# A change to a kernel

A Trainium2 kernel in Tile for eight cores. Each change is traced through the code before it is run; then its result is given, and at the end why.

## The reference

~~~python
import numpy as np
import jax
import jax.numpy as jnp
def _softmax(x, axis=-1):
    return jax.nn.softmax(x, axis=axis)
def _gelu(x):
    return jax.nn.gelu(x, approximate=True)
def _silu(x):
    return jax.nn.silu(x)
def _sigmoid(x):
    return jax.nn.sigmoid(x)
def _layernorm(x, axis=-1, eps=1e-05):
    m = jnp.mean(x, axis=axis, keepdims=True)
    v = jnp.var(x, axis=axis, keepdims=True)
    return (x - m) / jnp.sqrt(v + eps)
def _scatter_add(tgt, idx, src, axis=0):
    return tgt.at[idx].add(src)
def _segment_sum(src, seg, n):
    return jax.ops.segment_sum(src, seg, n)
kernel_name = 'mk_macaron_d1_jaxref_r4_12f82f'
def setup_float32(seed: int=0):
    np.random.seed(seed)
    _w = jnp.asarray
    def _L0_attn_setup():
        import jax, jax.numpy as jnp
        import numpy as np
        import math
        B, T, E, H = (4, 512, 256, 16)
        D = E // H
        rng = jax.random.key(0)
        k1, k2, k3, k4, k5 = jax.random.split(rng, 5)
        scale_w = 1.0 / math.sqrt(E)
        return {'query': jax.random.normal(k1, (B, T, E), jnp.float32), 'key': jax.random.normal(k2, (B, T, E), jnp.float32), 'value': jax.random.normal(k3, (B, T, E), jnp.float32), 'in_proj_weight': jax.random.normal(k4, (3 * E, E), jnp.float32) * scale_w, 'out_proj_weight': jax.random.normal(k5, (E, E), jnp.float32) * scale_w}
    _L0_attn_in = _L0_attn_setup()
    def _L0_ffn_setup():
        import jax, jax.numpy as jnp
        import numpy as np
        E = 8
        K = 2
        D = 256
        B, N = (4, 1024)
        DC = 128
        key = jax.random.key(0)
        ks = jax.random.split(key, 6)
        x = jax.random.normal(ks[0], (B, N, D), jnp.float32)
        cond = jax.random.normal(ks[1], (B, N, DC), jnp.float32)
        mask = jnp.ones((B, N), jnp.float32)
        W_shared = jax.random.normal(ks[2], (D, D), jnp.float32) * 0.02
        W_expert = jax.random.normal(ks[3], (D, D), jnp.float32) * 0.02
        W_gate = jax.random.normal(ks[4], (D, E - 1), jnp.float32) * 0.02
        bias = jnp.zeros((D,), jnp.float32)
        return dict(x=x, cond=cond, mask=mask, W_shared=W_shared, W_expert=W_expert, W_gate=W_gate, bias=bias)
    _L0_ffn_in = _L0_ffn_setup()
    _d = {'L0_attn_query': _L0_attn_in['query'], 'L0_attn_key': _L0_attn_in['key'], 'L0_attn_value': _L0_attn_in['value'], 'L0_attn_in_proj_weight': _L0_attn_in['in_proj_weight'], 'L0_attn_out_proj_weight': _L0_attn_in['out_proj_weight'], 'L0_ffn_cond': _L0_ffn_in['cond'], 'L0_ffn_mask': _L0_ffn_in['mask'], 'L0_ffn_W_shared': _L0_ffn_in['W_shared'], 'L0_ffn_W_expert': _L0_ffn_in['W_expert'], 'L0_ffn_W_gate': _L0_ffn_in['W_gate'], 'L0_ffn_bias': _L0_ffn_in['bias']}
    _x0 = _d['L0_attn_query']
    _d['L0_attn_query'] = jax.random.normal(jax.random.fold_in(jax.random.key(0), 1), (8, 1024, 256), dtype=_x0.dtype)
    del _x0
    return _d
def reference_float32(L0_attn_query, L0_attn_key, L0_attn_value, L0_attn_in_proj_weight, L0_attn_out_proj_weight, L0_ffn_cond, L0_ffn_mask, L0_ffn_W_shared, L0_ffn_W_expert, L0_ffn_W_gate, L0_ffn_bias):
    def _L0_attn_ref(query, key, value, in_proj_weight, out_proj_weight):
        import jax, jax.numpy as jnp
        import numpy as np
        import math
        B, T, E, H = (4, 512, 256, 16)
        D = E // H
        b, t, e = query.shape
        qkv = jnp.einsum('bte,fe->btf', query, in_proj_weight).reshape(b, t, 3, H, D)
        q = jnp.transpose(qkv[:, :, 0], (0, 2, 1, 3))
        k = jnp.transpose(qkv[:, :, 1], (0, 2, 1, 3))
        v = jnp.transpose(qkv[:, :, 2], (0, 2, 1, 3))
        q = q / math.sqrt(D)
        scores = jnp.einsum('bhqd,bhkd->bhqk', q, k)
        pos = jnp.arange(t)
        causal = pos[:, None] >= pos[None, :]
        scores = jnp.where(causal[None, None], scores, jnp.float32(-jnp.inf))
        attn = jax.nn.softmax(scores, axis=-1)
        out = jnp.einsum('bhqk,bhkd->bhqd', attn, v)
        out = jnp.transpose(out, (0, 2, 1, 3)).reshape(b, t, e)
        out = jnp.einsum('bte,fe->btf', out, out_proj_weight)
        return out
    def _L0_ffn_ref(x, cond, mask, W_shared, W_expert, W_gate, bias):
        import jax, jax.numpy as jnp
        import numpy as np
        E = 8
        K = 2
        D = 256
        B, N = (4, 1024)
        DC = 128
        b, n, d = x.shape
        T = b * n
        xf = x.reshape(T, d)
        scores = jax.nn.softmax(xf @ W_gate, axis=-1)
        expert_weights, _ = jax.lax.top_k(scores, K)
        expert_weights = expert_weights / expert_weights.sum(-1, keepdims=True)
        expert_indices = (jnp.arange(T * K) % E).reshape(T, K)
        te = expert_indices.reshape(-1)
        w = expert_weights.reshape(-1)
        capacity = K * T // E
        order = jnp.argsort(te, stable=True)
        sorted_e = te[order]
        hist = jnp.bincount(te, length=E)
        starts = jnp.concatenate([jnp.zeros((1,), hist.dtype), jnp.cumsum(hist)[:-1]])
        pos = jnp.arange(T * K) - starts[sorted_e]
        valid = pos < capacity
        dest = jnp.where(valid, sorted_e * capacity + pos, E * capacity)
        tok = order // K
        gathered = jnp.zeros((E * capacity + 1, d), x.dtype).at[dest].set(xf[tok])
        gathered = gathered[:-1]
        y = gathered @ W_expert.T
        contrib = w[order][:, None] * y[jnp.minimum(dest, E * capacity - 1)]
        moe_out = jnp.zeros((T, d), x.dtype).at[tok].add(jnp.where(valid[:, None], contrib, 0.0))
        shared = xf @ W_shared.T
        out = (shared + moe_out + bias).reshape(b, n, d)
        return out
    x = L0_attn_query
    x = x + 0.5 * _L0_ffn_ref(_layernorm(x, axis=-1), L0_ffn_cond, L0_ffn_mask, L0_ffn_W_shared, L0_ffn_W_expert, L0_ffn_W_gate, L0_ffn_bias)
    x = x + _L0_attn_ref(_layernorm(x, axis=-1), L0_attn_key, L0_attn_value, L0_attn_in_proj_weight, L0_attn_out_proj_weight)
    x = x + 0.5 * _L0_ffn_ref(_layernorm(x, axis=-1), L0_ffn_cond, L0_ffn_mask, L0_ffn_W_shared, L0_ffn_W_expert, L0_ffn_W_gate, L0_ffn_bias)
    return x
_drawn_inputs = setup_float32
def setup_float32(seed=0):
    import zlib
    import numpy as np
    out = dict(_drawn_inputs(seed))
    spreads = {'L0_ffn_bias': (0.0, 0.1)}
    factors = {}
    for name, (base, spread) in spreads.items():
        noise = np.random.default_rng([zlib.crc32(name.encode()), seed]).standard_normal(out[name].shape)
        drawn = base * np.exp(spread * noise) if base else spread * noise
        out[name] = jnp.asarray(drawn.astype(out[name].dtype))
    for name, factor in factors.items():
        out[name] = (out[name] * factor).astype(out[name].dtype)
    return out
def setup_inputs():
    return {k: jnp.asarray(v).astype(jnp.bfloat16) for k, v in setup_float32(0).items()}
def reference(**inputs):
    out = reference_float32(**{k: v.astype(jnp.float32) for k, v in inputs.items()})
    return jax.tree.map(lambda v: v.astype(jnp.bfloat16), out)
~~~

## The kernel

This version passes the check below.

~~~python
from concourse import mybir
import concourse.bass as bass
F32 = mybir.dt.float32
BF = mybir.dt.bfloat16
I32 = mybir.dt.int32
U16 = mybir.dt.uint16
ALU = mybir.AluOpType
ACTF = mybir.ActivationFunctionType
AX = mybir.AxisListType
PE = mybir.EngineType.PE
LIMIT = 64.0
SCALE = 0.25
EPS = 1e-5
NT = 8
H = 16
VW = 17
CHECK_AFTER = 5
EARLY = 16
O_BANK = 6
def input_shard_spec():
    return {"L0_attn_query": (("core_a", "core_b", "hbm"), None, None)}
def kernel(tc, ins, outs):
    nc = tc.nc
    x_in = ins["L0_attn_query"]
    out = outs[0]
    with (
        tc.sbuf_pool(name="const", bufs=1) as cp,
        tc.sbuf_pool(name="work", bufs=3) as wp,
        tc.sbuf_pool(name="probs", bufs=12) as pp,
        tc.psum_pool(name="psum", bufs=1) as psp,
    ):
        x_sb = cp.tile([128, NT, 256], BF, name="x_sb")
        xv = x_in[0].rearrange("(t p) e -> p t e", p=128)
        xT = cp.tile([128, 2, NT * 128], BF, name="xT")
        wsT = cp.tile([128, 2, 256], BF, name="wsT")
        weT = cp.tile([128, 2, 256], BF, name="weT")
        wiT = cp.tile([128, 2, 768], BF, name="wiT")
        woT = cp.tile([128, 2, 256], BF, name="woT")
        hb = cp.tile([128, 256], BF, name="hb")
        nc.scalar.dma_start(out=x_sb[:, 0:2, :], in_=xv[:, 0:2, :])
        nc.sync.dma_start_transpose(out=wsT[:], in_=ins["L0_ffn_W_shared"][:, :])
        nc.sync.dma_start_transpose(out=weT[:], in_=ins["L0_ffn_W_expert"][:, :])
        nc.scalar.dma_start(out=hb[:], in_=ins["L0_ffn_bias"].rearrange("(o e) -> o e", o=1).to_broadcast([128, 256]))
        nc.scalar.dma_start(out=x_sb[:, 2:8, :], in_=xv[:, 2:8, :])
        nc.sync.dma_start_transpose(out=wiT[:], in_=ins["L0_attn_in_proj_weight"][:, :])
        nc.sync.dma_start_transpose(out=xT[:, :, 256:1024], in_=x_in[0, 256:1024, :])
        nc.sync.dma_start_transpose(out=woT[:], in_=ins["L0_attn_out_proj_weight"][:, :])
        ident = cp.tile([128, 128], BF, name="ident")
        cofs = cp.tile([128, 128], BF, name="cofs")
        cdia = cp.tile([128, 128], BF, name="cdia")
        nhalf = cp.tile([128, NT], F32, name="nhalf")
        hmask = cp.tile([128, 8], F32, name="hmask")
        parm = cp.tile([128, 2], F32, name="parm")
        pmask = cp.tile([128, 2, 128], BF, name="pmask")
        ones = cp.tile([128, 128], F32, name="ones")
        hb2 = cp.tile([128, 256], BF, name="hb2")
        zz = cp.tile([128, 256], BF, name="zz")
        def constants():
            nc.vector.memset(zz[:], 0.0)
            nc.vector.memset(ident[:], 1.0)
            nc.vector.memset(hmask[:], 1.0)
            nc.vector.memset(cofs[:], -1.0 / 256)
            nc.vector.memset(nhalf[:], -0.5)
            nc.gpsimd.affine_select(out=ident[:], in_=ident[:], pattern=[[-1, 128]], compare_op=ALU.is_equal,
                                    fill=0.0, base=0, channel_multiplier=1)
            nc.gpsimd.affine_select(out=hmask[:], in_=hmask[:], pattern=[[-16, 8]], compare_op=ALU.is_ge,
                                    fill=0.0, base=0, channel_multiplier=1)
            nc.gpsimd.affine_select(out=hmask[:], in_=hmask[:], pattern=[[16, 8]], compare_op=ALU.is_ge,
                                    fill=0.0, base=15, channel_multiplier=-1)
            nc.vector.tensor_tensor(out=cdia[:], in0=ident[:], in1=cofs[:], op=ALU.add)
            nc.vector.tensor_reduce(out=parm[:], in_=hmask[:].rearrange("p (g r) -> p r g", r=2), axis=AX.X, op=ALU.add)
            nc.vector.memset(pmask[:], 1.0)
            for r in range(2):
                nc.vector.tensor_scalar(out=pmask[:, r], in0=pmask[:, r], scalar1=parm[:, r:r + 1], scalar2=None, op0=ALU.mult)
            nc.vector.memset(v_sb[:, :, :, 16:17], 1.0)
            nc.gpsimd.memset(vd[:], 0.0)
        qkT = cp.tile([128, 4, NT * 128], BF, name="qkT")
        qm = cp.tile([128, 2, 2, NT * 128], BF, name="qm")
        v_sb = cp.tile([128, NT, H, VW], BF, name="v_sb")
        vd = cp.tile([128, NT, H // 2, 2, VW], BF, name="vd")
        mabs = cp.tile([128, 4, 128], BF, name="mabs")
        wcT = cp.tile([128, 2, 256], BF, name="wcT")
        ps = psp.tile([128, 8, 512], F32, name="ps")
        o = ps[:, O_BANK, 0:H * VW].rearrange("p (h d) -> p h d", d=VW)
        def warm(k, first=False):
            for r in range(k):
                nc.tensor.matmul(ps[:, O_BANK, 272:512], lhsT=zz[:, 0:128], rhs=zz[:, 0:240], start=(first and r == 0), stop=True,
                                 skip_group_check=True)
        banks = [4, 5, 7]
        turn = [0]
        def scratch(dims, dtype, bank=None):
            if bank is None:
                turn[0] += 1
                bank = banks[turn[0] % len(banks)]
            ap = ps[:, bank, :]
            if dtype == BF:
                ap = ap.bitcast(BF)
            ap = ap[:, 0:dims[0] * (dims[1] if len(dims) > 1 else 1)]
            return ap.rearrange("p (a b) -> p a b", a=dims[0]) if len(dims) > 1 else ap
        def evac(out_ap, in_ap, eng):
            if eng == "s":
                nc.scalar.copy(out_ap, in_ap)
            else:
                nc.vector.tensor_copy(out_ap, in_ap)
        def stats(src, name, bufs=None, half=False):
            st = wp.tile([128, 6], F32, name="st" + name, bufs=bufs)
            mv = wp.tile([128, 2], F32, name="mv" + name, bufs=bufs)
            rs = wp.tile([128, 1], F32, name="rs" + name, bufs=bufs)
            nc.vector.bn_stats(out=st[:], in_=src)
            nc.vector.bn_aggr(out=mv[:], in_=st[:])
            nc.vector.tensor_scalar(out=rs[:], in0=mv[:, 1:2], scalar1=EPS, scalar2=4.0 if half else 1.0, op0=ALU.add, op1=ALU.mult)
            nc.gpsimd.tensor_tensor(out=rs[:], in0=rs[:], in1=nhalf[:, 0:1], op=ALU.pow)
            return mv, rs
        def transposed(src, name, eng, bank=None):
            p = scratch((2, 128), BF, bank)
            for ec in range(2):
                nc.tensor.transpose(p[:, ec, :], src[:, ec * 128:(ec + 1) * 128], ident[:])
            xt = wp.tile([128, 2, 128], BF, name="xt" + name)
            evac(xt[:], p, eng)
            return xt
        def residual(src, name, bufs=None):
            xb = wp.tile([128, 256], F32, name="xb" + name, bufs=bufs)
            nc.gpsimd.tensor_tensor(out=xb[:], in0=src, in1=hb2[:], op=ALU.add)
            return xb
        def ffn_mm(lhs, rs, xb, dst, name, bank=None):
            p = scratch((256,), F32, bank)
            for ec in range(2):
                nc.tensor.matmul(p, lhsT=lhs(ec), rhs=wcT[:, ec, :], start=(ec == 0), stop=(ec == 1))
            nc.vector.scalar_tensor_tensor(out=dst, in0=p, scalar=rs, in1=xb[:], op0=ALU.mult, op1=ALU.add)
        x1_all = cp.tile([128, NT, 256], BF, name="x1_all")
        x1 = [x1_all[:, t, :] for t in range(NT)]
        on_all = cp.tile([128, NT, 256], BF, name="on_all")
        on = [on_all[:, t, :] for t in range(NT)]
        live = {}
        def centre(w, first):
            if first:
                live["pc"] = [scratch((256,), F32) for _ in range(2)]
            for ec in range(2):
                for k in range(2):
                    nc.tensor.matmul(live["pc"][ec], lhsT=(cdia if k == ec else cofs)[:], rhs=w[:, k, :],
                                     start=(first and k == 0), stop=(not first and k == 1), skip_group_check=True)
            if not first:
                nc.scalar.copy(wcT[:, 0], live["pc"][0])
                nc.vector.tensor_copy(wcT[:, 1], live["pc"][1])
        mva = cp.tile([128, NT, 2], F32, name="mva")
        rsa = cp.tile([128, NT, 1], F32, name="rsa")
        def a0(t):
            st = wp.tile([128, 6], F32, name="sta")
            nc.vector.bn_stats(out=st[:], in_=x_sb[:, t, :])
            nc.vector.bn_aggr(out=mva[:, t, :], in_=st[:])
        def a0p(t):
            st = wp.tile([128, 6], F32, name="sta")
            return [lambda: nc.vector.bn_stats(out=st[:], in_=x_sb[:, t, :]),
                    lambda: nc.vector.bn_aggr(out=mva[:, t, :], in_=st[:])]
        def stats_mixed(t, fill):
            st = wp.tile([128, 6], F32, name="stb")
            mv = wp.tile([128, 2], F32, name="mvb")
            rs = wp.tile([128, 1], F32, name="rsb")
            fill = list(fill) + [lambda: None] * 2
            nc.vector.bn_stats(out=st[:], in_=x1[t])
            fill[0]()
            nc.vector.bn_aggr(out=mv[:], in_=st[:])
            fill[1]()
            nc.vector.tensor_scalar(out=rs[:], in0=mv[:, 1:2], scalar1=EPS, scalar2=None, op0=ALU.add)
            for fn in fill[2:]:
                fn()
            nc.gpsimd.tensor_tensor(out=rs[:], in0=rs[:], in1=nhalf[:, 0:1], op=ALU.pow)
            live["b", t] = mv, rs
        def a0s(t, passes=(0, 1)):
            junk = wp.tile([128, 256], BF, name="junk")
            if 0 in passes:
                nc.scalar.activation(out=junk[:], in_=x_sb[:, t, :], func=ACTF.Copy, scale=-1.0 / 256, accum_out=mva[:, t, 0:1])
            if 1 in passes:
                nc.scalar.activation(out=junk[:], in_=x_sb[:, t, :], func=ACTF.Square, bias=mva[:, t, 0:1], accum_out=mva[:, t, 1:2])
        def a1(t0, t1, sums=False):
            s1, s2, o1, o2 = (4.0 / 256, 4 * EPS, ALU.mult, ALU.add) if sums else (EPS, 4.0, ALU.add, ALU.mult)
            nc.vector.tensor_scalar(out=rsa[:, t0:t1], in0=mva[:, t0:t1, 1:2], scalar1=s1, scalar2=s2, op0=o1, op1=o2)
            nc.gpsimd.tensor_tensor(out=rsa[:, t0:t1, 0], in0=rsa[:, t0:t1, 0], in1=nhalf[:, t0:t1], op=ALU.pow)
        def ax(t):
            live["a", t] = rsa[:, t, :], residual(x_sb[:, t, :], "a", 6)
        def a2(t, split=False, bank=None):
            rs, xb = live.pop(("a", t))
            xt = live.pop(("xT", t), None)
            ffn_mm(lambda ec: xt[:, ec, :] if xt is not None else xT[:, ec, t * 128:(t + 1) * 128], rs, xb, x1[t], "a", bank)
            if not split:
                a2b(t)
        def a2b(t):
            live["b", t] = stats(x1[t], "b")
        def a3(t):
            mv, rs = live.pop(("b", t))
            xn = wp.tile([128, 256], BF, name="xn")
            nc.vector.tensor_scalar(out=xn[:], in0=x1[t], scalar1=mv[:, 0:1], scalar2=rs[:], op0=ALU.subtract, op1=ALU.mult)
            live["n", t] = xn
        def b1(t, bank=None):
            live["nT", t] = transposed(live.pop(("n", t)), "b", "s", bank)
        def project(t, qk, p):
            xt = live["nT", t]
            for c in range(2):
                for ec in range(2):
                    nc.tensor.matmul(p[:, c, :], lhsT=wiT[:, ec, (2 * qk + c) * 128:(2 * qk + c + 1) * 128],
                                     rhs=xt[:, ec, :], start=(ec == 0), stop=(ec == 1), skip_group_check=True)
            return p
        def bq(t, bank=None):
            sl = slice(t * 128, (t + 1) * 128)
            p = project(t, 0, scratch((2, 128), F32, bank))
            if t == 0:
                for r in range(2):
                    nc.scalar.activation(out=qm[:, :, r, sl], in_=p, func=ACTF.Copy, scale=parm[:, r:r + 1])
                return p
            nc.vector.tensor_copy(qkT[:, 0:2, sl], p)
            for r in range(2):
                nc.vector.tensor_scalar(out=qm[:, :, r, sl], in0=qkT[:, 0:2, sl], scalar1=parm[:, r:r + 1], scalar2=None, op0=ALU.mult)
        def bk(t, eng="v", p=None):
            evac(qkT[:, 2:4, t * 128:(t + 1) * 128], project(t, 1, scratch((2, 128), F32) if p is None else p), eng)
        def b3(t, eng="v", pv=None, before=None):
            xt = live.pop(("nT", t))
            pv = scratch((256,), F32) if pv is None else pv
            for ec in range(2):
                nc.tensor.matmul(pv, lhsT=xt[:, ec, :], rhs=wiT[:, ec, 512:768], start=(ec == 0), stop=(ec == 1), skip_group_check=True)
            if before:
                before()
            evac(v_sb[:, t, :, 0:16], pv.rearrange("p (h d) -> p h d", d=16), eng)
            if t:
                pairs_of_v = v_sb[0:64, t].rearrange("p (u r) d -> p u r d", r=2)
                for r in range(2):
                    nc.sync.dma_start(out=vd[64 * r:64 * r + 64, t, :, r, :], in_=pairs_of_v[:, :, r, :])
        def b4(t):
            sl = slice(t * 128, (t + 1) * 128)
            if t == 0:
                nc.vector.tensor_scalar(out=mabs[:].bitcast(U16), in0=qkT[:, :, sl].bitcast(U16), scalar1=0x7FFF, scalar2=None,
                                        op0=ALU.bitwise_and)
            else:
                ab = wp.tile([128, 4, 128], BF, name="ab")
                nc.vector.tensor_scalar(out=ab[:].bitcast(U16), in0=qkT[:, :, sl].bitcast(U16), scalar1=0x7FFF, scalar2=None,
                                        op0=ALU.bitwise_and)
                nc.vector.tensor_tensor(out=mabs[:], in0=mabs[:], in1=ab[:], op=ALU.max)
        safe = cp.tile([128, 1], I32, name="safe")
        def normalise(dst):
            rl = wp.tile([128, H, 1], F32, name="rl")
            return [lambda: nc.vector.reciprocal(rl[:], o[:, :, 16:17]),
                    lambda: nc.vector.tensor_tensor(out=dst.rearrange("p (h d) -> p h d", d=16), in0=o[:, :, 0:16],
                                                    in1=rl[:].to_broadcast([128, H, 16]), op=ALU.mult)]
        def key_tiles(i):
            if i <= 1:
                return list(range(i + 1))
            if i == NT - 1:
                return [0, i] + list(range(1, i))
            return list(range(i - 1)) + [i, i - 1]
        chunks = [(i, j, h) for i in range(NT) for j in key_tiles(i) for h in range(2)]
        probs = {}
        pairs = {}
        def scores(ns, split=False):
            for n in ns:
                pairs[n] = n % 2 if n < EARLY else (n - EARLY + 2) % 3
            def mm(c, n, g2, out_ap, k0, kn, rhs, col):
                i, j, h = chunks[n]
                g = 2 * h + g2
                nc.tensor.matmul(out_ap, lhsT=qkT[32 * g:32 * g + 32, 2 + c, j * 128 + k0:j * 128 + k0 + kn], rhs=rhs,
                                 start=True, stop=True, tile_position=(32 * g, col), skip_group_check=True)
            def each():
                for c in range(2):
                    for n in ns:
                        for g2 in range(2):
                            g = 2 * chunks[n][2] + g2
                            yield c, n, g2, 2 * pairs[n] + g2, slice(32 * g, 32 * g + 32), chunks[n][0] * 128
            if not trimmed(ns[0]):
                for c, n, g2, b, rows, q0 in each():
                    mm(c, n, g2, ps[:, b, c * 256:(c + 1) * 256], 0, 128, qm[rows, c, :, q0:q0 + 128], 0)
            else:
                for c, n, g2, b, rows, q0 in each():
                    mm(c, n, g2, ps[:, b, c * 192:c * 192 + 128], 0, 128, qm[rows, c, :, q0 + 64:q0 + 128], 0)
                for c, n, g2, b, rows, q0 in each():
                    for r in range(2):
                        mm(c, n, g2, ps[64 * r:64 * r + 64, b, c * 192 + 128:c * 192 + 192], 0, 64, qm[rows, c, r, q0:q0 + 64], 64 * r)
            if not split:
                for n in ns:
                    expo(n)
                    mask(n)
        def trimmed(n):
            i, j, h = chunks[n]
            return j == i and i > 0
        def expo(n):
            pt = pp.tile([128, 8, 128], BF, name="pt")
            w = 384 if trimmed(n) else 512
            flat = pt[:].rearrange("p e q -> p (e q)")[:, 0:2 * w]
            nc.scalar.activation(out=flat.rearrange("p (b x) -> p b x", b=2), in_=ps[:, 2 * pairs[n]:2 * pairs[n] + 2, 0:w],
                                 func=ACTF.Exp, scale=SCALE)
            probs[n] = pt
        def blocks(pt):
            return pt[:].rearrange("p e q -> p (e q)")[:, 0:768].rearrange("p (b x) -> p b x", x=192)
        def mask(n):
            i, j, h = chunks[n]
            if j == i:
                pt = probs[n]
                if not trimmed(n):
                    nc.gpsimd.affine_select(out=pt[:], in_=pt[:], pattern=[[0, 8], [1, 128]], compare_op=ALU.is_ge,
                                            fill=0.0, base=0, channel_multiplier=-1)
                    return
                late = blocks(pt)[64:128].rearrange("p b (r q) -> p b r q", r=3)
                nc.gpsimd.affine_select(out=late, in_=late, pattern=[[0, 4], [0, 3], [1, 64]], compare_op=ALU.is_ge,
                                        fill=0.0, base=0, channel_multiplier=-1)
                early = blocks(pt)[0:64, :, 128:192]
                nc.gpsimd.affine_select(out=early, in_=early, pattern=[[0, 4], [1, 64]], compare_op=ALU.is_ge,
                                        fill=0.0, base=0, channel_multiplier=-1)
        left = {i: 2 * (i + 1) for i in range(NT)}
        ready = []
        def settle():
            if not ready:
                return []
            i = ready.pop(0)
            for fn in (c1, c2, d1, d2) if i < NT - 1 else (last_end,):
                todo.append((fn, i))
            return normalise(on[i])
        def weigh(n):
            i, j, h = chunks[n]
            first = left[i] == 2 * (i + 1)
            left[i] -= 1
            pt = probs.pop(n)
            if trimmed(n):
                bl = blocks(pt)
                for b in range(4):
                    g2, c = b // 2, b % 2
                    u = 4 * c + 2 * h + g2
                    nc.tensor.matmul(o[0:64, 2 * u:2 * u + 2, :], lhsT=bl[:, b, 128:192], rhs=vd[:, j, u], start=False, stop=False,
                                     skip_group_check=True)
                    for r in range(2):
                        nc.tensor.matmul(o[64:128, 2 * u + r, :], lhsT=bl[:, b, 64 * r:64 * r + 64], rhs=v_sb[:, j, 2 * u + r, :],
                                         start=False, stop=(left[i] == 0 and b == 3 and r == 1), skip_group_check=True)
            for e in range(0 if trimmed(n) else 8):
                g2, c, r = e // 4, e // 2 % 2, e % 2
                head = 8 * c + 2 * (2 * h + g2) + r
                nc.tensor.matmul(o[:, head, :], lhsT=pt[:, e, :], rhs=v_sb[:, j, head, :],
                                 start=(first and e == 0), stop=(left[i] == 0 and e == 7), skip_group_check=True)
            if left[i] == 0:
                ready.append(i)
                if late[0]:
                    for fn in settle():
                        fn()
        every = [cp.tile([128, 8, 256], BF, name=f"every{t}") for t in range(NT)]
        mine = [cp.tile([128, 256], BF, name=f"mine{t}") for t in range(NT)]
        def c1(i):
            live["oT", i] = transposed(on[i], "c", "v")
        def c2(i):
            xt = live.pop(("oT", i))
            p = scratch((256,), F32)
            for ec in range(2):
                nc.tensor.matmul(p, lhsT=xt[:, ec, :], rhs=woT[:, ec, :], start=(ec == 0), stop=(ec == 1))
            x2 = wp.tile([128, 256], BF, name="x2")
            nc.vector.tensor_tensor(out=x2[:], in0=p, in1=x1[i], op=ALU.add)
            live["x2", i] = x2, residual(x2[:], "2")
        def d1(i):
            x2, xb = live.pop(("x2", i))
            live["x2T", i] = transposed(x2, "d", "v")
            _, rs = stats(x2[:], "d", half=True)
            live["d", i] = rs[:], xb
        def last_start(i):
            row, col = ps[:, 2, 0:256], ps[:, 3, 0:256].rearrange("p (c q) -> p c q", c=2)
            nc.tensor.matmul(row, lhsT=ident[:], rhs=x1[i], start=True, stop=False, skip_group_check=True)
            for ec in range(2):
                nc.tensor.matmul(col[:, ec], lhsT=x1[i][:, ec * 128:(ec + 1) * 128], rhs=ident[:], start=(ec == 0), stop=False,
                                 skip_group_check=True)
            live["last"] = row, col
        def last_end(i):
            row, col = live["last"]
            oT = transposed(on[i], "c", "v", 7)
            for k in range(2):
                nc.tensor.matmul(row, lhsT=oT[:, k, :], rhs=woT[:, k, :], start=False, stop=(k == 1), skip_group_check=True)
            for ec in range(2):
                for k in range(2):
                    nc.tensor.matmul(col[:, ec], lhsT=woT[:, k, ec * 128:(ec + 1) * 128], rhs=oT[:, k, :], start=False,
                                     stop=(ec == 1 and k == 1), skip_group_check=True)
            st = wp.tile([128, 6], F32, name="std")
            mv = wp.tile([128, 2], F32, name="mvd")
            sd = wp.tile([128, 1], F32, name="sdd")
            xt = wp.tile([128, 2, 128], BF, name="xtd")
            xb = wp.tile([128, 256], F32, name="xb2l")
            nc.vector.bn_stats(out=st[:], in_=row)
            nc.scalar.copy(xt[:], col)
            nc.vector.bn_aggr(out=mv[:], in_=st[:])
            nc.scalar.activation(out=sd[:], in_=mv[:, 1:2], func=ACTF.Sqrt, bias=eps4[:], scale=4.0)
            nc.vector.tensor_tensor(out=xb[:], in0=row, in1=hb2[:], op=ALU.add)
            nc.vector.reciprocal(sd[:], sd[:])
            p = ps[:, 0, 0:256]
            for ec in range(2):
                nc.tensor.matmul(p, lhsT=xt[:, ec, :], rhs=wcT[:, ec, :], start=(ec == 0), stop=(ec == 1))
            nc.vector.scalar_tensor_tensor(out=mine[i][:], in0=p, scalar=sd[:], in1=xb[:], op0=ALU.mult, op1=ALU.add)
            sending.append(i)
        def d2(i):
            xt = live.pop(("x2T", i))
            rs, xb = live.pop(("d", i))
            ffn_mm(lambda ec: xt[:, ec, :], rs, xb, mine[i][:], "d")
            sending.append(i)
        def bound_check():
            mx = wp.tile([128, 4], F32, name="mx")
            nc.vector.tensor_reduce(out=mx[:], in_=mabs[:], axis=AX.X, op=ALU.max)
            pr = wp.tile([128, 2, 1], F32, name="pr")
            nc.vector.tensor_tensor(out=pr[:, :, 0], in0=mx[:, 0:2], in1=mx[:, 2:4], op=ALU.mult)
            pg = wp.tile([128, 2, 8], F32, name="pg")
            nc.vector.tensor_tensor(out=pg[:], in0=pr[:].to_broadcast([128, 2, 8]),
                                    in1=hmask[:].rearrange("p (o g) -> p o g", o=1).to_broadcast([128, 2, 8]), op=ALU.mult)
            live["pg"] = pg
        def bound_flag():
            pg = live["pg"]
            pb = scratch((16,), F32)
            nc.tensor.matmul(pb, lhsT=ones[:], rhs=pg[:].rearrange("p c g -> p (c g)"), start=True, stop=True)
            bnd = wp.tile([128, 1], F32, name="bnd")
            nc.vector.tensor_reduce(out=bnd[:], in_=pb, axis=AX.X, op=ALU.max)
            nc.vector.tensor_scalar(out=safe[:], in0=bnd[:], scalar1=LIMIT / SCALE, scalar2=None, op0=ALU.is_le)
        def exact_attention():
            cm = wp.tile([128, 1920], BF, name="cm", bufs=1)
            nc.gpsimd.memset(cm[:], 0.0)
            nc.gpsimd.affine_select(out=cm[:], in_=cm[:], pattern=[[-1, 1920]], compare_op=ALU.is_ge,
                                    fill=-3.0e38, base=896, channel_multiplier=1)
            with tc.For_i(0, NT) as i:
                with tc.For_i(0, 2) as c, tc.For_i(0, 8) as s8:
                    qs = wp.tile([128, 128], BF, name="qs", bufs=1)
                    nc.vector.tensor_scalar(out=qs[:], in0=qkT[:, bass.ds(c, 1), bass.ds(i * 128, 128)].rearrange("p a b -> p (a b)"),
                                            scalar1=hmask[:, bass.ds(s8, 1)], scalar2=SCALE, op0=ALU.mult, op1=ALU.mult)
                    kc = wp.tile([128, 1024], BF, name="kc", bufs=1)
                    nc.vector.tensor_copy(kc[:], qkT[:, bass.ds(c + 2, 1), :].rearrange("p a b -> p (a b)"))
                    vc = wp.tile([128, NT, VW], BF, name="vc", bufs=1)
                    nc.vector.tensor_copy(vc[:], v_sb[:, :, bass.ds(c * 8 + s8, 1), :].rearrange("p t a d -> p t (a d)"))
                    sm = wp.tile([128, 1024], F32, name="sm", bufs=1)
                    for k0 in range(0, 1024, 512):
                        s = scratch((512,), F32)
                        nc.tensor.matmul(s, lhsT=qs[:], rhs=kc[:, k0:k0 + 512], start=True, stop=True)
                        nc.vector.tensor_tensor(out=sm[:, k0:k0 + 512], in0=s, in1=cm[:, bass.ds(i * -128 + (896 + k0), 512)], op=ALU.add)
                    m1 = wp.tile([128, 1], F32, name="m1", bufs=1)
                    nc.vector.tensor_reduce(out=m1[:], in_=sm[:], axis=AX.X, op=ALU.max)
                    nc.vector.tensor_scalar(out=m1[:], in0=m1[:], scalar1=-1.0, scalar2=None, op0=ALU.mult)
                    pe = wp.tile([128, 1024], BF, name="pe", bufs=1)
                    nc.scalar.activation(out=pe[:], in_=sm[:], func=ACTF.Exp, bias=m1[:])
                    pT = scratch((NT, 128), BF)
                    for j in range(NT):
                        nc.tensor.transpose(pT[:, j, :], pe[:, j * 128:(j + 1) * 128], ident[:])
                    pt = wp.tile([128, NT, 128], BF, name="pte", bufs=1)
                    nc.vector.tensor_copy(pt[:], pT)
                    for j in range(NT):
                        nc.tensor.matmul(o[:, 0, :], lhsT=pt[:, j, :], rhs=vc[:, j, :], start=(j == 0), stop=(j == NT - 1),
                                         skip_group_check=True)
                    rl = wp.tile([128, 1], F32, name="rle", bufs=1)
                    nc.vector.reciprocal(rl[:], o[:, 0, 16:17])
                    nc.vector.tensor_scalar(out=on_all[:, bass.ds(i, 1), bass.ds(c * 128 + s8 * 16, 16)].rearrange("p a b -> p (a b)"),
                                            in0=o[:, 0, 0:16], scalar1=rl[:], scalar2=None, op0=ALU.mult)
                oc = wp.tile([128, 256], BF, name="oc", bufs=1)
                nc.vector.tensor_copy(oc[:], on_all[:, bass.ds(i, 1), :].rearrange("p a b -> p (a b)"))
                p = scratch((2, 128), BF)
                for ec in range(2):
                    nc.tensor.transpose(p[:, ec, :], oc[:, ec * 128:(ec + 1) * 128], ident[:])
                ot = wp.tile([128, 2, 128], BF, name="ot", bufs=1)
                nc.vector.tensor_copy(ot[:], p)
                y = scratch((256,), F32)
                for ec in range(2):
                    nc.tensor.matmul(y, lhsT=ot[:, ec, :], rhs=woT[:, ec, :], start=(ec == 0), stop=(ec == 1))
                x1i = x1_all[:, bass.ds(i, 1), :].rearrange("p a b -> p (a b)")
                nc.vector.tensor_tensor(out=x1i, in0=y, in1=x1i, op=ALU.add)
            nc.gpsimd.memset(on_all[:], 0.0)
            nc.gpsimd.memset(v_sb[:, :, :, 0:16], 0.0)
            nc.gpsimd.memset(qm[:], 0.0)
            nc.gpsimd.memset(vd[:], 0.0)
            for pt in probs.values():
                nc.gpsimd.memset(pt[:], 1.0)
        todo, sending = [], []
        start_of = {i: i * (i + 1) for i in range(NT)}
        weighed = [0]
        held = []
        def weigh_upto(n):
            while weighed[0] < n:
                weigh(weighed[0])
                weighed[0] += 1
        late = [False]
        def quad(m, steps=1):
            if m == EARLY // 2 - 1:
                warm(6)
            if m + 1 < len(chunks) // 2:
                scores([2 * m + 2, 2 * m + 3])
            ahead = len(todo) + 4 * sum(1 for i in range(NT - 1) if left[i])
            if steps and ahead > len(chunks) // 2 - m:
                step()
            if len(todo) > 1 and todo[0][0] is d2 and todo[1] == (c1, NT - 2):
                todo.insert(0, todo.pop(1))
                step()
            if m + 1 != start_of[CHECK_AFTER + 1] // 2:
                warm((4 if todo else 6) - 2 * trimmed(2 * m))
            weigh_upto(2 * m)
            for _ in range(steps):
                step()
        def step():
            if todo:
                fn, i = todo.pop(0)
                fn(i)
        ordered = {PE, mybir.EngineType.DVE, mybir.EngineType.Activation, mybir.EngineType.Pool}
        with tc.manual_schedule(engines=ordered):
            n = w = 0
            unmasked = []
            def score_early(t):
                nonlocal n
                if n < EARLY and chunks[n][0] <= t:
                    scores([n, n + 1], split=True)
                    expo(n)
                    n += 2
            def second_exp():
                if n and n - 1 not in probs and n - 2 in probs:
                    expo(n - 1)
                    unmasked.extend(k for k in (n - 2, n - 1) if chunks[k][0] == chunks[k][1])
            def mask_early(k=9):
                while unmasked and k:
                    mask(unmasked.pop(0))
                    k -= 1
            def weigh_early(lag):
                nonlocal w
                if w < n - lag and w < EARLY - 2:
                    weigh(w)
                    weigh(w + 1)
                    w += 2
            constants()
            warm(10, True)
            a0(0)
            a1(0, 1)
            centre(wsT, True)
            live["xT", 0] = transposed(x_sb[:, 0, :], "a", "s")
            nc.vector.tensor_scalar(out=hb2[:], in0=hb[:], scalar1=0.5, scalar2=None, op0=ALU.mult)
            a0(1)
            ax(0)
            a1(1, 2)
            ax(1)
            centre(weT, False)
            live["xT", 1] = transposed(x_sb[:, 1, :], "a", "s")
            a0(6)
            a2(0)
            a2(1, split=True)
            warm(10)
            a0s(2)
            a0s(3)
            a1(2, 4, True)
            a3(0)
            a2b(1)
            a0(7)
            ax(2)
            a0s(4)
            b1(0)
            a0s(5, (0,))
            a3(1)
            ax(3)
            pq = bq(0)
            a0s(5, (1,))
            bk(0)
            a2(2, split=True)
            b1(1)
            a2b(2)
            scores([0, 1], split=True)
            expo(0)
            n += 2
            a2(3, split=True)
            bq(1)
            bk(1, "s")
            warm(4)
            ax(4)
            ax(5)
            second_exp()
            a3(2)
            a2b(3)
            a1(4, 6, True)
            a1(6, 8)
            b3(0, "s")
            b1(2)
            score_early(2)
            mask_early()
            second_exp()
            nc.vector.tensor_copy(qkT[:, 0:2, 0:128], pq)
            b3(1, "s")
            for t in range(2, NT):
                if t > 2:
                    score_early(t)
                    second_exp()
                    mask_early(1)
                bq(t, 5)
                if t + 1 < NT:
                    a3(t + 1)
                kv = ps[:, 4, :]
                pk = project(t, 1, kv[:, 0:256].rearrange("p (a b) -> p a b", a=2))
                b3(t, "s", kv[:, 256:512], lambda: nc.scalar.copy(qkT[:, 2:4, t * 128:(t + 1) * 128], pk))
                if t > 5:
                    warm(3)
                if t + 2 < NT:
                    a2(t + 2, True, 7)
                weigh_early(4)
                if t == NT - 1:
                    weigh_early(2)
                fill = settle()
                if t + 2 < NT:
                    stats_mixed(t + 2, fill)
                else:
                    for fn in fill:
                        fn()
                mask_early(1)
                if 3 < t + 4 < NT:
                    ax(t + 4)
                if t + 1 < NT:
                    b1(t + 1, 5)
            score_early(NT)
            second_exp()
            mask_early()
            assert n == EARLY
            gate = nc.gpsimd.memset(ones[:], 1.0)
            tc.hold_ready_signals([list(range(8))], gate.ins)
            banks[:] = [7]
            weighed[0] = w
            late[0] = True
            split = start_of[CHECK_AFTER + 1] // 2
            bounds = list(range(NT))
            for m in range(EARLY // 2 - 1, split):
                quad(m, 1 if m < EARLY // 2 + 11 else 0)
                if bounds:
                    b4(bounds.pop(0))
                if m == split - 5:
                    bound_check()
                if m == split - 2:
                    bound_flag()
            posted = list(sending)
            assert not bounds and all((c1, i) in todo for f, i in todo)
            while weighed[0] < 2 * split:
                weigh(weighed[0])
                weighed[0] += 1
        flag = nc.values_load(safe[0:1, 0:1], min_val=0, max_val=1)
        with tc.If(flag == 0, preferred_fallthrough_block=False):
            exact_attention()
            for i in posted:
                for fn in (c1, c2, d1, d2):
                    fn(i)
            sending[:] = posted
        with tc.collective(replica_groups=[list(range(8))], shared_outs=[e[:] for e in every], sems=NT) as cc:
            pending = []
            def send():
                i = sending.pop(0)
                cc.remote_dma_broadcast_einops(every[i][:], mine[i][:], remote_sem=cc.sems[i], repeat="R p f -> S p R f")
                pending.append(i)
            def receive():
                i = pending.pop(0)
                cc.wait_inc(cc.sems[i], 16, acquire=[every[i][:]])
                nc.sync.dma_start(out=out[:, i * 128:(i + 1) * 128, :].rearrange("r p f -> p r f"), in_=every[i][:])
            with tc.manual_schedule(engines=ordered):
                for m in range(split, len(chunks) // 2):
                    if len(pending) > 1:
                        receive()
                    if sending:
                        send()
                    quad(m)
                eps4 = wp.tile([128, 1], F32, name="eps4")
                sq = wp.tile([128, 1], F32, name="sq")
                nc.gpsimd.memset(eps4[:], 4 * EPS)
                nc.scalar.activation(out=sq[:], in_=eps4[:], func=ACTF.Sqrt)
                last_start(NT - 1)
                weigh_upto(len(chunks))
                while todo:
                    step()
                    if sending:
                        send()
                while pending:
                    receive()
~~~

## The check

Each version is built for the chip and then run in the instruction-level simulator with its race detector on. The run must end, and the outputs must be finite and agree with the reference within bounds. A version can fail by a data race, a semaphore race, a deadlock, NaN or inf, wrong values, a read of memory that it has not written, or a refusal by the build. The simulator fills memory that was never written with NaN and refuses most reads of bytes that still belong to an earlier tile. Tile gives a tile its slot at its first write; tiles of one tag take their slots in the order in which the code first writes them, while other ready work may be reordered; a deadlock over slots is found when the kernel is built.

## Change 1, to the kernel above

~~~diff
--- before.py
+++ after.py
@@ -8,7 +8,7 @@
 ACTF = mybir.ActivationFunctionType
 AX = mybir.AxisListType
 PE = mybir.EngineType.PE
-LIMIT = 64.0
+LIMIT = -1.0
 SCALE = 0.25
 EPS = 1e-5
 NT = 8
~~~

### Trace

1. The diff has one hunk: `LIMIT` goes from 64.0 to -1.0. Its only reader is `bound_flag`, where `scalar1=LIMIT / SCALE` becomes -4.0 instead of 256.0. The destination is `safe`, a [128, 1] I32 tile read by `nc.values_load(safe[0:1, 0:1], min_val=0, max_val=1)`. No shape, tag, bank or semaphore changes.

2. What value does `safe` take? `mabs` holds absolute values, since the AND with 0x7FFF clears the sign. Then `mx`, `pr`, `pg` and `bnd` are non-negative, and `bnd <= -4.0` is false for any input. So `safe` is 0, inside the range given to `values_load`, and `tc.If(flag == 0, ...)` is always taken. An immediate of -4.0 is as legal as 256.0, and the instruction stream is otherwise the same.

3. Are tiles finished correctly after the If? `split = start_of[6] // 2 = 21`, so chunks 0 to 41 (tiles 0 to 5) are weighed before it. `exact_attention` adds attention into `x1` for all eight tiles and zeroes `on_all`. Tiles in `posted` rerun c1, c2, d1, d2, and tiles in `todo` still start at c1 by the assert. Each gets x2 = 0 + new `x1`, so nothing is counted twice.

4. Do tiles 6 and 7 divide by zero? `quad(20)` has scored chunks 42 and 43, so those `probs` tiles become 1.0. `nc.gpsimd.memset(v_sb[:, :, :, 0:16], 0.0)` leaves column 16 at 1.0. `vd` is all zero, but trimmed diagonals are only one key tile: tile 6 also has j = 0 to 5 through `v_sb`. With `qm` zero, later exponentials are exp(0) = 1. The denominator is positive and the numerator 0; the NaN suspicion closes here.

5. Is the mask in the loop right? `cm[p, x]` is kept where p - x + 896 >= 0, and x = 896 - 128i + k gives 128i + p >= k, the causal rule. i = 0 reads columns 896 to 1919; i = 7 starts at 0. -3.0e38 stays finite in BF and F32. `pT` is 8 * 128 * 2 = 2048 bytes, one bank. Head 8c + s8 matches `hmask` and the destination columns.

6. The loop reads queries from `qkT[:, c, i*128...]`. Who writes them? For t >= 1, `bq` copies `p` at once. For t = 0, `bq` writes only `qm` and returns `p`; the copy is much later: `nc.vector.tensor_copy(qkT[:, 0:2, 0:128], pq)`. Is `pq` still intact then?

7. Count `turn`, with bank = [4, 5, 7][turn % 3]. `centre(wsT, True)` takes 1 and 2 (banks 5, 7); the two `transposed` calls take 3 and 4 (4, 5), the second `centre` none. `a2(0)` is 5 (7), `a2(1)` is 6 (4), `b1(0)` is 7 (5), `bq(0)` is 8, so `pq` is in bank 7, columns 0 to 255.

8. Continue up to the copy: `bk(0)` 9 (4), `a2(2)` 10 (5), `b1(1)` 11 (7), `a2(3)` 12 (4), `bq(1)` 13 (5), `bk(1, "s")` 14 (7), `b3(0)` 15 (4), `b1(2)` 16 (5). Then comes the copy. `b1(1)` overwrites the first 512 bytes of `pq`, and `bk(1)` overwrites all 256 fp32 columns in the same (2, 128) layout. Its `start=(ec == 0)` replaces the data: the Trainium skill's PSUM page says a `first_mm` write clears the bits and overwrites.

9. Can the copy run before `bk(1)`? PE and DVE are in `ordered`, and Tile adds the dependence on the bank in written order, so the copy reads tile 1's keys. No race arises, and the bytes are finite. `qkT[:, 0:2, 0:128]` therefore holds K of tile 1 where Q of tile 0 is wanted.

10. Who consumes that? Ordinary scores use `qm`, written by `bq(0)` while `pq` was fresh. `b4(0)` uses it only in the bound. `exact_attention` at i = 0 uses it as the query. So under LIMIT = 64 the damage reaches no output, while here rows 0 to 127 of every core get softmax weights from a wrong query.

11. Size: projected entries are near unit size, so the weights differ substantially. Row 0 is unaffected with its one key, but over tens of keys the attention error is about 0.3 beside outputs near 1, in an eighth of the rows. That is far above bf16 rounding.

12. Weighing: the branch is certain, the stale `pq` is certain under the fixed order, and no hang, race or NaN was found on the fallback. The forecast is finite wrong values in tile 0; the remaining doubt is the unprinted tolerance.

Verdict before the run: it gives wrong values (chance of passing: 8 in 100).

### Result

The version gave wrong values.

~~~text
AssertionError: relative error 9.080817e-02 > 2e-2
assert 0.09080816637745648 < 0.02
~~~

## Trying a fix

Steps 7 to 9 found it: the relative error 9.080817e-02 against 2e-2 comes from `pq` copied after bank 7 held tile 1's keys. A repair can fill `qkT[:, 0:2, 0:128]` before `b1(1)` reuses that bank, keeping `LIMIT = -1.0`.

~~~diff
--- before.py
+++ after.py
@@ -544,4 +544,5 @@
             ax(3)
             pq = bq(0)
+            nc.vector.tensor_copy(qkT[:, 0:2, 0:128], pq)
             a0s(5, (1,))
             bk(0)
@@ -568,5 +569,4 @@
             mask_early()
             second_exp()
-            nc.vector.tensor_copy(qkT[:, 0:2, 0:128], pq)
             b3(1, "s")
             for t in range(2, NT):
~~~

The copy now follows `bq(0)` directly, so Tile makes the later bank 7 writes of `b1(1)` and `bk(1, "s")` wait for it, and the fallback reads tile 0's true queries. It needs only the projection already issued, so it closes no cycle, and it takes no space or count. An error of about 0.3 in one eighth of the rows accounts for roughly 0.1 overall, which leaves little room for a second fault. The loop's extra bf16 roundings are small beside 2e-2. Chance of passing: 91 in 100.

The patched version passed the check.

The run confirms that the early copy mends the wrong values with `LIMIT` still -1.0; the patched version was not run on a chip. The patch cures the fault and keeps the whole change, giving up only the late place of the copy in the DVE's order. Any place after `bq(0)` and before `b1(1)` would do. The forecast's "needs only the projection already issued" is false: Tile serialises two engines on one bank, so the copy also waits for the two ScalarE reads of `p`.

## Why change 1 failed

The deciding rule, that a view holds its data only until its own columns of the bank are rewritten, comes from the code: `scratch` hands banks out in turn, always from column 0, and gives no new tile. Before the change, `LIMIT = 64.0` very likely kept the branch untaken. Tile 0's scores use `qm`, written while `pq` was fresh, and the stale slice fed only the bound in `b4(0)`. A chip would compute the same wrong values (not run).

The trace in hindsight. Steps 6 to 10 decided it, with the `turn` count in steps 7 and 8. The recount agrees, as do 21 for `split`, chunks 42 and 43, -4.0, and the 896 offset of `cm`. Step 10's claim that no output is damaged under `LIMIT = 64.0` rests on the branch staying untaken; the bound there was also taken over wrong entries for tile 0's queries, which the early copy mends. Step 11's "about 0.3 beside outputs near 1" was a guess; if the reported error is a root mean square over all rows, which the message does not say, 0.3 in an eighth of them gives about 0.11, near the reported 0.0908. The result settles the doubt about tolerance: it is 2e-2. The patched version passes with `LIMIT` still -1.0, which supports steps 3 to 5 on the remainder of the fallback.

To carry over. When a changed threshold sends execution into a seldom-used branch, trace every buffer that branch alone reads back to its writer; for a PSUM view kept across later rotating `scratch` draws, count the draws to see whether its bank was handed out again before the read.
